# A change to a kernel

A Trainium2 kernel in raw Bass. Each change is traced through the code before it is run; then its result is given, and at the end why.

## The inputs

From the reference program:

~~~python
kernel_name = 'mk_gps_d1_gnn_r8_c30f04'
~~~

The reference program's inputs, by name, type and shape:

~~~text
x: float32 [1250, 512]
src: int32 [20000]
dst: int32 [20000]
L0_gnn_eps: float32 []
L0_gnn_W1: float32 [512, 1024]
L0_gnn_b1: float32 [1024]
L0_gnn_g1: float32 [1024]
L0_gnn_be1: float32 [1024]
L0_gnn_W2: float32 [1024, 512]
L0_gnn_b2: float32 [512]
L0_gnn_g2: float32 [512]
L0_gnn_be2: float32 [512]
L0_mix_Wq: float32 [512, 512]
L0_mix_bq: float32 [512]
L0_mix_Wk: float32 [512, 512]
L0_mix_bk: float32 [512]
L0_mix_Wv: float32 [512, 512]
L0_mix_bv: float32 [512]
L0_mix_Wp: float32 [512, 512]
L0_mix_bp: float32 [512]
L0_ffn_hash_proj: float32 [4, 512, 64]
L0_ffn_W1: float32 [64, 512, 256]
L0_ffn_W2: float32 [64, 256, 512]
~~~

## The kernel

This version passes the check below. Parts that the changes do not touch are left out, as marked.

~~~python
import concourse.bass as bass
from concourse import mybir
from contextlib import ExitStack
import math
F32 = mybir.dt.float32
I32 = mybir.dt.int32
U32 = mybir.dt.uint32
BF16 = mybir.dt.bfloat16
F16 = mybir.dt.float16
F32R = mybir.dt.float32r
ALU = mybir.AluOpType
ACT = mybir.ActivationFunctionType
AX = mybir.AxisListType
N = 1250
NT = 10
D = 512
HID = 1024
NE = 20000
ET = 157
WIN = 28
WMAX, KSLOT = 44, 960
OHG = 4
SPREAD = 15
BATCH = [(0, 1), (1, 3), (3, 6), (6, 10)]
NX, NY = 6, 4
CH = [(0, 418), (418, 416), (834, 416)]
NEXP = 64
CAP = 156
FILL = 10
def rows(i):
    return min(128, N - 128 * i)
def window(t, m):
    a, b = 128 * t, min(128 * (t + m), NE)
    sigma = math.sqrt(128 * m) * N * max(a + b, 256) / (NE * NE)
    return 2 * math.ceil((N * (b * b - a * a) / (NE * NE) + 2 + 6 * sigma) / 2)
# ... lines 36 to 48 left out
GRP = edge_groups()
NG = len(GRP)
def front_schedule():
    due = []
    def at(t, *step):
        due.append((t, len(due), step))
    begin, pair, unit, turn = 12.0, 6.0, 2.7, 1.5
    spent = 0
    at(11.2, "prep", 0)
    at(17.0, "prep", 1)
# ... lines 59 to 67 left out
    for q, (a, b) in enumerate(BATCH):
        at(8.3 + 1.7 * (b - 1) + 0.5, "sq", q)
        at(8.3 + 1.7 * (b - 1) + 0.9, "rr", q)
    for i in range(NT):
        k = begin + pair * i
        xt = k - (3.0 if i else 1.5)
        at(xt - 1.2, "xn", i)
        at(xt, "xt", i)
        at(xt + 1, "xtc", i)
        for q in range(4):
            at(k + pair * q / 8, "kmm", i, q)
            at(k + pair * (1.45 + q / 8), "gmm", i, q)
        at(k + pair / 2 + 0.3, "kadd", i)
        at(k + pair / 2 + 1.2, "kexp", i)
        at(k + pair / 2 + 2.4, "phi", i)
        at(k + pair / 2 + 3.2, "xh", i)
    done = begin + pair * (NT + 0.95)
    at(done + 0.1, "ks")
    at(done + 0.2, "gts")
    at(done + 0.9, "ksc")
# ... lines 88 to 96 left out
    for c in range(3):
        base = first + 10 * turn * c
        for i in range(NT):
            if c == 0:
                at(base + turn * i - 1.7, "xl", i)
            at(base + turn * i - 2.0, "conv", c, i)
            at(base + turn * i, "agg", c, i)
        zb = base + (3.5 if c else 2.5)
# ... lines 105 to 132 left out
GROUPS = [(0, 4), (4, 8), (8, NT)]
ARGMAX = [(0, 3), (3, 6), (6, 8), (8, NT)]
def route_order():
    order = [("lgp", i) for i in range(5)]
    for i in range(NT):
        order += [("lgp", i)] if i >= 5 else []
        order += [("lgt", i), ("lgc", i)]
        order += [("am", q) for q, (_, e) in enumerate(ARGMAX) if e == i + 1]
    for i in range(NT):
        order += [("rt", i), ("xac", i)]
    return order + [("pick",)]
def bank_plan(order):
    filled, plan = [0] * 8, {}
    def fill(key, *banks):
        for b in banks:
            filled[b] += 1
        plan[key] = [(b, filled[b]) for b in banks]
    mix, nb = 0, 0
    for step in order:
        kind = step[0]
# ... lines 153 to 172 left out
        elif kind in ("flag", "z"):
# ... lines 174 to 176 left out
        elif kind in ("m", "p"):
# ... lines 178 to 196 left out
    for step in expert_order():
# ... lines 198 to 200 left out
def expert_order():
    order = [("tr", 0)]
    for r in range(32):
        order += [("tr", r + 1)] if r + 1 < 32 else []
        order.append(("up", r))
        order += [("down", r - 1)] if r >= 2 else []
        order.append(("hid", r))
        order += [("down", 0)] if r == 0 else []
    return order + [("down", 31)]
def gnn_mix_moe(nc, x_in, edg_in, chk_in, wcol_in, low_in, w1g, w2g, wqkvp, hp_in, vec_in, brow_in, cst_in, we_in, out):
    xn_d = nc.dram_tensor("xn_rows", [N, D], F32, kind="Internal").ap()
    xx_d = nc.dram_tensor("xx_rows", [N, D], F32, kind="Internal").ap()
    y_d = nc.dram_tensor("y_rows", [2 * N, D], F32, kind="Internal").ap()
    with ExitStack() as ctx:
        def sb(name, shape, dt=F32):
            return ctx.enter_context(nc.sbuf_tensor(name, shape, dt))
        def sem(name):
            return ctx.enter_context(nc.semaphore("s_" + name))
        mm, transpose = nc.tensor.matmul, nc.tensor.transpose
        V, A, G = nc.vector, nc.scalar, nc.gpsimd
        SPLIT, END = 20240, 44204
        cuts = [0, 5000, 10000, SPLIT, 27896, 32896, 36992, END]
        with ExitStack() as names:
            ROUND = [names.enter_context(nc.sbuf_tensor(f"ROUND_{q}", [128, cuts[q + 1] - cuts[q]], F32R))
                     for q in range(len(cuts) - 1)]
        BIG1 = sb("BIG1", [128, SPLIT])
        BIG2 = sb("BIG2", [128, END - SPLIT])
        def big(first, size):
            return BIG1[:, first:first + size] if first < SPLIT else BIG2[:, first - SPLIT:first - SPLIT + size]
        def rounded(first, size):
            q = max(k for k in range(len(ROUND)) if cuts[k] <= first)
            return ROUND[q][:, first - cuts[q]:first - cuts[q] + size]
        def by(ap, k):
            return ap.rearrange("p (k n) -> p k n", k=k)
        XA = sb("XA", [128, NT, D])
        CST = sb("CST", [128, 743])
        VEC = sb("VEC", [128, 45])
        XG4 = sb("XG4", [128, D])
        KSUM = sb("KSUM", [128, D])
        KVB = sb("KVB", [128, 4, 128])
        KSB = sb("KSB", [128, 4, 128])
        KS32 = sb("KS32", [128, 4, 32])
        EDG = sb("EDG", [128, 2, ET], I32)
        LOROW = sb("LOROW", [1, NG], I32)
        FLAG = sb("FLAG", [1, 4])
        FLAGI = sb("FLAGI", [1, 4], I32)
        EST = sb("EST", [128, 4])
        DC = sb("DC", [128, 2])
        IC = sb("IC", [128, 2], I32)
        ST = sb("ST", [128, NT, 6])
        MV = sb("MV", [128, NT, 2])
        RR = sb("RR", [128, NT])
        NM = sb("NM", [128, NT])
        RP1 = sb("RP1", [128, NT])
        BST = sb("BST", [128, 2, 3, 6])
        BMV = sb("BMV", [128, 2, 8])
        NBQ = sb("NBQ", [128, 4])
        BQ1 = sb("BQ1", [128, 4])
        OPE = sb("OPE", [128, 1])
        EPS = sb("EPS", [128, 1])
        TRIB = sb("TRIB", [128, 128], BF16)
        ONEB = sb("ONEB", [128, 128], BF16)
        TIDX = sb("TIDX", [128, 32], I32)
        SCIDX = sb("SCIDX", [128, 32], I32)
        PS = ctx.enter_context(nc.psum_tensor("PS", [128, 8, 512], F32))
        IDN = CST[:, 0:128]
        TRI = CST[:, 128:256]
        IOTA = CST[:, 256:544]
        BD = CST[:, 544:672]
        VAL = CST[:, 672:682]
        AID = CST[:, 682:702]
        ONE = CST[:, 742:743]
        b1, g1, be1 = VEC[:, 0:8], VEC[:, 8:16], VEC[:, 16:24]
        b2, g2, be2, bq = VEC[:, 24:28], VEC[:, 28:32], VEC[:, 32:36], VEC[:, 36:40]
        bv = VEC[:, 41:45]
        XT0, XN0, AT0, QT0, KK0, TM0, RW0, BR0, OH0 = 0, 10000, 20240, 27896, 32896, 34944, 36992, 41088, 42112
        XT, HTL, HTH = by(big(XT0, 5000), 4), by(rounded(XT0, 5000), 4), by(rounded(XT0 + 5000, 5000), 4)
        HTHf = HTH.bitcast(F32)
        XN, XNL, XNH = by(big(XN0, 5120), NT), by(rounded(XN0, 5120), NT), by(rounded(XN0 + 5120, 5120), NT)
        XNHf, XNLf = XNH.bitcast(F32), XNL.bitcast(F32)
        AT16 = by(big(AT0, 6250).bitcast(F16), NT)
        ATR = [rounded(AT0 + 6400 + 418 * s, 418) for s in range(3)]
        QT = by(big(QT0, 5000), 4)
        QZL, QZH = by(rounded(QT0, 5000), 4), by(rounded(RW0, 5000), 4)
        QZHf = QZH.bitcast(F32)
        GTS = by(big(KK0, 2048), 4)
        TMP = by(big(TM0, 2048), 4)
        WV = by(big(TM0, 2048), 4)
        WK, WQ = by(big(RW0, 2048), 4), by(big(RW0 + 2048, 2048), 4)
        PHI = [TMP[:, 0, :], TMP[:, 2, :], big(KK0, 512), big(KK0 + 512, 512)]
        BK, BP = big(BR0, 512), KSB[:, :, :].rearrange("p r e -> p (r e)")
        KEYOH = by(big(XT0 + 5000, OHG * KSLOT // 2).bitcast(F16), OHG)
        SRCOH = big(XT0 + 7240, OHG * 256).bitcast(F16).rearrange("p (g m w) -> p g m w", g=OHG, m=4)
        KEYF, SMF, NSM = (big(XT0 + 8264 + ET * q, ET) for q in range(3))
        IOTA16 = big(XT0 + 5000 + OHG * KSLOT // 2, NT * WMAX // 2).bitcast(F16)
        DIF = by(big(XT0 + 8884, 512).bitcast(F16), 8)
        WP = by(big(OH0, 2048), 4)
        CHK, WCOL = by(big(KK0, 2 * ET).bitcast(I32), 2), big(KK0 + 3 * ET, ET)
        SELB = big(XT0 + 9868, 128)
        KBI, REL, ORD = (big(XT0 + 9396 + ET * q, ET) for q in range(3))
        FRWi = big(KK0 + 2 * ET, ET)[0:1, :].bitcast(I32)
        ZR = [XG4[:, 0:418], KVB[:, :, :].rearrange("p r e -> p (r e)")[:, 0:418], XG4[:, 0:418]]
        ML, MH = by(rounded(AT0, 2048), 4), by(rounded(AT0 + 2048, 2048), 4)
# ... lines 304 to 314 left out
        HPX = by(big(XT0 + 5000, 1028), 4)
        HP = HPX[:, :, 0:256]
        ZERO = KVB[:, :, :].rearrange("p r e -> p (r e)")
        XNF = XN
        GXW = big(TM0, 512)
        OHW = big(TM0 + 512, 256)
        IOTAW = IOTA[:, 0:250]
        TM2 = by(big(40720, 2048), 4)
        RB = big(42768, 1152)
        RT = big(XT0, 4608)
        LG = big(41232, 2560).rearrange("p (a e) -> p a e", a=4 * NT)
        WIN1, WIN2 = (big(43792 + 160 * q, 160).rearrange("p (i a b) -> p i a b", i=NT, a=4) for q in range(2))
        IOTB, REV = big(44112, 32).bitcast(BF16), big(44144, 32).bitcast(BF16)
        AHL = big(44176, 20).bitcast(BF16)
        AHI, ALO = AHL[:, 0:20], AHL[:, 20:40]
        S1 = big(18316, 1924)
        off = [0]
        def scr(n):
            off[0] += n
            return S1[:, off[0] - n:off[0]]
        IOTAQ = scr(64).bitcast(F16)
        BEFORE = scr(16).rearrange("p (a b) -> p a b", a=4)
        SAME = scr(20)
        MX, IR, RANK = scr(40), scr(40), scr(40)
        PICK = scr(80).rearrange("p (i k h) -> p i k h", i=NT, k=2)
        REST = scr(20)
        SEL = scr(10).bitcast(BF16)
        SELI, ODDI = scr(20).bitcast(I32), scr(20).bitcast(I32)
        ODD, SIGN, BASE, PAIR = scr(20), scr(20), scr(20), scr(20)
        RAW, POSf, QS = scr(20), scr(20), scr(20)
        NM2, RSTD, VHX = scr(NT), scr(32), scr(32)
        BSX = scr(12).rearrange("p (j a) -> p j a", j=2)
        MVX = scr(4).rearrange("p (j a) -> p j a", j=2)
        SHX, NWT = scr(2).bitcast(I32), scr(2)
        FIRST = scr(1)
        QP = scr(10).bitcast(F16)
        OHS = scr(320).bitcast(BF16).rearrange("p (i e) -> p i e", i=NT)
        EQB = scr(768).bitcast(BF16).rearrange("p (a e) -> p a e", e=NEXP)
        OHE = RT[:, 0:640].bitcast(BF16).rearrange("p (i k e) -> p i k e", i=NT, k=2)
        PRD = RT[:, 640:1920].rearrange("p (i k e) -> p i k e", i=NT, k=2)
        LQ = RT[:, 1920:3200].bitcast(BF16).rearrange("p (a q) -> p a q", a=20)
        RP, RPH, RPL = (RT[:, 3200 + 320 * q:3520 + 320 * q].bitcast(BF16).rearrange("p (a r) -> p a r", a=20)
                        for q in range(3))
        VIDX = RT[:, 4200:4264].rearrange("p (a r) -> p a r", a=2)
        XG = [TM2[:, 0, :], TM2[:, 1, :], TM2[:, 2, :], XG4[:, :], big(4608, D), big(5120, D)]
        HG = S1[:, 900:1412].rearrange("p (s d) -> p s d", s=2)
        HT = TM2[:, 3, :].rearrange("p (s d) -> p s d", s=2)
        XTT = [a[:, :, :].rearrange("p r e -> p (r e)") for a in (KSB, KVB)]
        YS = [RB[:, 0:512], RB[:, 512:1024], KSUM[:, :], big(4096, D)]
        YL = big(6028, 10240).rearrange("p (i a d) -> p i a d", i=NT, a=2)
        yv = y_d.rearrange("(t a) d -> t a d", a=2)
        ring = [big(q, 2048) for q in [6028, 8076, 14220, 16268, 10124, 12172, *range(20240, 38673, 2048)]]
        ring += [XA[:, 4 * q:4 * q + 4, :].rearrange("p i d -> p (i d)") for q in range(2)]
        ring += [big(0, 2048), big(2048, 2048)]
        NR = len(ring)
        NPR = NR // 2
        HALVED = [NPR, 31]
        def slot(e):
            return e if e < NR else slot(2 * ((e - NR) // 2) + (e - NR) % 2)
        order = front_schedule()
        plan = bank_plan(order)
        ro = expert_order()
        def at_of(key):
            return plan[key][0]
        full = [sem(f"full{b}") for b in range(8)]
        moved = [sem(f"moved{b}") for b in range(8)]
# ... lines 381 to 383 left out
        sd_w = {n: sem("d_w" + n) for n in "kvqp"}
        sd_we = [sem(f"d_we{q}") for q in range(NPR)]
        sd_half, sd_xx, sd_xal = sem("d_half"), sem("d_xx"), sem("d_xal")
# ... lines 387 to 391 left out
            sem(n) for n in ("pool", "key", "dif", "oh", "soa", "sod", "koh", "st", "sq", "rr", "xn", "xh", "xl", "res0",
                             "kr", "ke", "phi", "ksum", "g", "ope", "qr", "qe", "q", "atr",
                             "agg", "hth", "htl", "qz", "qzl", "kvt", "mh"))
        (s_link, s_w1h, s_w1s, s_w2s, s_nv, s_ns, s_nb, s_relu, s_h1h, s_h1s, s_xst, s_rstd, s_nm, s_sel, s_par, s_lgz, s_ohs, s_lq,
         s_tidx, s_res, s_most) = (
            sem(n) for n in ("link", "w1h", "w1s", "w2s", "nv", "ns", "nb", "relu", "h1h", "h1s", "xst", "rstd", "nm", "sel",
                             "par", "lgz", "ohs", "lq", "tidx", "res", "most"))
# ... lines 399 to 403 left out
        EX = big(20240, 2048)
# ... lines 405 to 410 left out
        IT, IS = big(26640, 1)[0:M2, :].bitcast(I32), big(26641, 1)[0:M2, :].bitcast(I32)
        DSTC, SRCC = EDG[:, 1, :], EDG[:, 0, :]
        NKEY = {"key": 1, "bad": 2, "flag": 3}
        TILES = [0] + [t + m for t, m, _ in GRP]
        SRC_ON_ACT = [g % 3 != 0 for g in range(NG)]
        def stored(sems, last, n):
            return [(sems[q % n], 16 * (q // n + 1)) for q in range(max(0, last - n + 1), last + 1)]
        def conv_free(j):
            if j % NT == NT - 1:
                b, use = plan["agg", j // NT][3]
                return full[b], use
            return s_agg, (j // NT) * (NT - 1) + j % NT + 1
        def end_of_experts(eng):
            eng.wait_ge(s_res, 1)
            b, use = at_of(("down", 31))
            eng.wait_ge(full[b], use)
            for sm, value in stored(sd_ys, 31, NY):
                eng.wait_ge(sm, value)
        def tensor(pe):
            def products(o, ah, al, bh, bl, first, last):
                mm(o, ah, bh, start=first, stop=False)
                mm(o, ah, bl, start=False, stop=False)
                return mm(o, al, bh, start=False, stop=last)
            def bank(key):
                b, use = at_of(key)
                if use > 1:
                    pe.wait_ge(moved[b], use - 1)
                return b, use
            for step in order:
                kind = step[0]
                if kind == "xt":
                    i, n = step[1], rows(step[1])
                    if i == 0:
                        pe.wait_ge(sd_cst, 16)
                    pe.wait_ge(s_xn, i + 1)
                    b, use = bank(step)
                    for k in range(4):
                        ins = transpose(PS[:, b, 128 * k:128 * k + n], XN[0:n, i, 128 * k:128 * k + 128], IDN[0:n, 0:n])
                    ins.then_inc(full[b], 1)
                elif kind == "kmm":
                    i, k = step[1:]
                    n, cs, (b, use) = rows(i), slice(128 * i, 128 * i + rows(i)), at_of(("k", i))
                    if k == 0:
                        bx, ux = at_of(("xt", i))
                        pe.wait_ge(moved[bx], ux)
                        if i == 0:
                            pe.wait_ge(sd_w["k"], 16)
                        bank(("k", i))
                    ins = mm(PS[0:n, b, :], XT[:, k, cs], WK[:, k, :], start=(k == 0), stop=(k == 3))
                    if k == 3:
                        ins.then_inc(full[b], 1)
                elif kind == "gmm":
                    i, k = step[1:]
                    n = rows(i)
                    if k == 0:
                        pe.wait_ge(s_phi, i + 1)
                    ins = mm(PS[:, 4 + k, :], XN[0:n, i, 128 * k:128 * k + 128], PHI[i % 4][0:n, :], start=(i == 0),
                             stop=(i == NT - 1))
                    if i == NT - 1:
                        b, use = plan["gts"][k]
                        ins.then_inc(full[b], 1)
                    elif k == 3:
                        ins.then_inc(s_g, 1)
                elif kind == "ks":
                    b, use = bank(step)
                    pe.wait_ge(s_ksum, NT)
                    mm(PS[:, b, :], KVB[:, 0, :], KSUM[:, :], start=True, stop=True).then_inc(full[b], 1)
                    b, use = plan[step][1]
# ... lines 479 to 494 left out
                    ins.then_inc(full[b], 1)
                elif kind == "qmm":
                    r, c, k = step[1:]
                    (o, w), (b, use) = CH[c], at_of(("q", r, c))
                    f = slice(128 * r, 128 * r + 128)
                    if k == 0:
                        if r == 0 and c == 0:
                            pe.wait_ge(sd_w["q"], 16)
                        bank(("q", r, c))
                    ins = mm(PS[:, b, 0:w], WQ[:, k, f], XT[:, k, o:o + w], start=(k == 0), stop=(k == 3))
                    if k == 3:
                        ins.then_inc(full[b], 1)
                elif kind == "z":
# ... lines 508 to 520 left out
                elif kind == "agg":
                    c, i = step[1:]
                    n, (o, w) = rows(i), CH[c]
                    j = NT * c + i
                    pe.wait_ge(s_atr, j + 1)
                    if c == 0:
                        pe.wait_ge(s_xl, i + 1)
                    for f4 in range(4):
                        b, use = plan["agg", c][f4]
                        f = slice(128 * f4, 128 * f4 + 128)
# ... lines 531 to 595 left out
            def rows_of_x(f):
                pe.wait_ge(s_res0, NT)
                for g, (a, e) in enumerate(GROUPS):
                    b, use = bank(("xat", f, g))
                    for i in range(a, e):
                        ins = transpose(PS[:, b, 128 * (i - a):128 * (i - a) + rows(i)], XA[0:rows(i), i, 128 * f:128 * f + 128],
                                        IDN[0:rows(i), 0:rows(i)])
                    ins.then_inc(full[b], 1)
# ... lines 604 to 718 left out
        def vector(dve):
            done = [0]
            def link(ins):
                done[0] += 1
                ins.then_inc(s_link, 1)
                dve.wait_ge(s_link, done[0])
# ... lines 725 to 729 left out
            for step in order:
# ... lines 731 to 821 left out
                                    ALU.add).then_inc(moved[b], 1)
                elif kind == "qphi":
                    r, c = step[1:]
                    o, w = CH[c]
                    dve.wait_ge(s_qe, 4 * c + r + 1)
                    V.tensor_tensor(QT[:, r, o:o + w], QT[:, r, o:o + w], TMP[:, 2 * (r % 2) + 1, 0:w],
                                    ALU.max).then_inc(s_q, 1)
                elif kind == "xl":
                    i, n = step[1], rows(step[1])
                    dve.wait_ge(s_xh, i + 1)
                    if i < NT - 1:
                        dve.wait_ge(s_g, i + 1)
                    else:
                        b, use = plan["gts"][3]
                        dve.wait_ge(full[b], use)
                    V.tensor_tensor(XNL[0:n, i, :], XN[0:n, i, :], XNHf[0:n, i, :], ALU.subtract).then_inc(s_xl, 1)
                elif kind == "zr":
                    c = step[1]
                    b, use = at_of(("z", c))
                    dve.wait_ge(full[b], use)
                    if c == 2:
                        for bb, ub in plan["zb", 0]:
                            dve.wait_ge(full[bb], ub)
                    V.reciprocal(ZR[c][:, 0:CH[c][1]], PS[:, b, 0:CH[c][1]]).then_inc(moved[b], 1)
                elif kind == "flagd":
                    b, use = at_of(("flag",))
# ... lines 848 to 858 left out
                elif kind == "qzl":
# ... lines 860 to 862 left out
                    V.tensor_tensor(QZL[:, r, o:o + w], QT[:, r, o:o + w], QZHf[:, r, o:o + w],
                                    ALU.subtract).then_inc(s_qzl, 1)
                elif kind == "ht":
                    f, c = step[1:]
                    (b, use), (o, w) = plan["agg", c][f], CH[c]
                    dve.wait_ge(s_ope, 3)
                    dve.wait_ge(full[b], use)
                    V.scalar_tensor_tensor(XT[:, f, o:o + w], XT[:, f, o:o + w], OPE[:, 0:1], PS[:, b, 0:w], ALU.mult,
                                           ALU.add).then_inc(moved[b], 1)
                elif kind == "htl":
# ... lines 873 to 875 left out
                    V.tensor_tensor(HTL[:, f, o:o + w], XT[:, f, o:o + w], HTHf[:, f, o:o + w],
                                    ALU.subtract).then_inc(s_htl, 1)
                elif kind == "kvd":
                    b, use = at_of(("kvt",))
# ... lines 880 to 895 left out
                elif kind == "ml":
                    r, (b, use) = step[1], at_of(("m", step[1]))
                    dve.wait_ge(s_mh, r + 1)
                    V.tensor_tensor(ML[:, r, :], PS[:, b, :], MHf[:, r, :], ALU.subtract).then_inc(moved[b], 1)
                elif kind == "pa":
                    i, n, (b, use) = step[1], rows(step[1]), at_of(("p", step[1]))
                    dve.wait_ge(full[b], use)
                    V.scalar_tensor_tensor(XA[0:n, i, :], XA[0:n, i, :], RP1[0:n, i:i + 1], PS[0:n, b, :], ALU.mult,
                                           ALU.add).then_inc(moved[b], 1)
                elif kind == "w1l":
                    t = step[1]
                    dve.wait_ge(s_w1h, t + 1)
                    V.tensor_tensor(W1L[:, t, :], W1[:, t, :], W1Hf[:, t, :], ALU.subtract).then_inc(s_w1s, 1)
            def residual(i):
                n, (b, use) = rows(i), at_of(("p", i))
                dve.wait_ge(moved[b], use)
                V.scalar_tensor_tensor(XA[0:n, i, :], XA[0:n, i, :], NM[0:n, i:i + 1], BP[0:n, :], ALU.add,
                                       ALU.add).then_inc(s_res0, 1)
# ... lines 914 to 942 left out
            def add_x(f):
                for g, (a, e) in enumerate(GROUPS):
                    o, w = 128 * a, min(128 * e, N) - 128 * a
                    b, use = at_of(("xat", f, g))
                    dve.wait_ge(full[b], use)
                    dve.wait_ge(s_relu, 9 + f if f < 3 else 12 + g)
                    V.tensor_tensor(H2[:, f, o:o + w], H2[:, f, o:o + w], PS[:, b, 0:w], ALU.add).then_inc(moved[b], 1)
# ... lines 950 to 1048 left out
            def spread(p):
                for j in range(2):
                    r = 2 * p + j
                    dve.wait_ge(sd_xg[r % NX], 16 * (r // NX + 1))
                    V.bn_stats(BSX[:, j, :], XG[r % NX]).then_inc(s_xst, 1)
                    dve.wait_ge(s_xst, r + 1)
                    ins = V.bn_aggr(MVX[:, j, :], BSX[:, j, :])
                link(ins)
                link(V.tensor_scalar(VHX[:, 2 * p:2 * p + 2], MVX[:, :, 1], 1e-5, 0.5, ALU.add, ALU.mult))
            def root(p):
                v, y = VHX[:, 2 * p:2 * p + 2], RSTD[:, 2 * p:2 * p + 2]
                link(V.tensor_scalar(SHX, v.bitcast(I32), 1, None, ALU.arith_shift_right))
                link(V.tensor_scalar(y.bitcast(I32), SHX, -1.0, float(0x5f3759df - 2 ** 22 - 2 ** 31), ALU.mult, ALU.add))
                for q in range(3):
                    link(V.tensor_tensor(NWT, y, y, ALU.mult))
                    link(V.tensor_tensor(NWT, NWT, v, ALU.mult))
                    ins = V.scalar_tensor_tensor(y, NWT, 1.5, y, ALU.subtract, ALU.mult)
                    if q < 2:
                        link(ins)
                ins.then_inc(s_rstd, 1)
# ... lines 1069 to 1103 left out
        def scalar(act):
            act.dma_start(CST[:, :], cst_in[:, 0:743]).then_inc(sd_cst, 16)
            act.dma_start(WK, wqkvp[0].rearrange("(k p) n -> p k n", p=128)).then_inc(sd_w["k"], 16)
            act.dma_start(VEC[:, :], vec_in[:, :]).then_inc(sd_vec, 16)
            act.dma_start(BK, brow_in[:, 0:512]).then_inc(sd_brow, 16)
            act.dma_start(BP, brow_in[:, 512:1024]).then_inc(sd_brow, 16)
            act.dma_start(SELB, cst_in[:, 743:871]).then_inc(sd_brow, 16)
            act.dma_start(WQ, wqkvp[2].rearrange("(k p) n -> p k n", p=128)).then_inc(sd_w["q"], 16)
            act.dma_start(WP, wqkvp[3].rearrange("(k p) n -> p k n", p=128)).then_inc(sd_w["p"], 16)
            for step in order:
                kind = step[0]
                if kind == "sq":
# ... lines 1116 to 1120 left out
                elif kind == "xn":
                    i, n = step[1], rows(step[1])
                    act.wait_ge(s_rr, 1 + sum(i >= b for _, b in BATCH[:-1]))
                    A.activation(XN[0:n, i, :], XA[0:n, i, :], ACT.Identity, bias=NM[0:n, i:i + 1],
                                 scale=RR[0:n, i:i + 1]).then_inc(s_xn, 1)
                elif kind == "xtc":
                    i, n, (b, use) = step[1], rows(step[1]), at_of(("xt", step[1]))
                    act.wait_ge(full[b], use)
                    pv = PS[:, b, :].rearrange("p (k n) -> p k n", k=4)[:, :, 0:n]
                    A.copy(XT[:, :, 128 * i:128 * i + n], pv).then_inc(moved[b], 1)
                elif kind == "xh":
                    i, n = step[1], rows(step[1])
                    act.wait_ge(s_xn, i + 1)
                    A.copy(XNH[0:n, i, :], XN[0:n, i, :]).then_inc(s_xh, 1)
                elif kind == "oh" and SRC_ON_ACT[step[1]]:
                    g, (t0, m, w) = step[1], GRP[step[1]]
# ... lines 1137 to 1161 left out
                elif kind == "gts":
                    for k in range(4):
                        b, use = plan["gts"][k]
                        act.wait_ge(full[b], use)
                        if k == 0:
                            act.wait_ge(s_ksum, NT)
                        A.copy(GTS[:, k, :], PS[:, b, :]).then_inc(moved[b], 1)
                elif kind == "qact":
                    r, c = step[1:]
                    (o, w), (b, use) = CH[c], at_of(("q", r, c))
                    e1 = TMP[:, 2 * (r % 2) + 1, 0:w]
                    m = 4 * c + r
                    if m < 2:
                        act.wait_ge(s_phi, NT)
                        act.wait_ge(s_ope, 3)
                    else:
# ... lines 1178 to 1211 left out
            def norm(t, m, buf):
                act.wait_ge(s_nv, t + 1)
                A.activation(m[:, 3:4], m[:, 2:3], ACT.Sqrt).then_inc(s_ns, 1)
                act.wait_ge(s_nb, t + 1)
                for a, e in GROUPS if t == 11 else [(0, NT)]:
                    part = buf[:, 128 * a:min(128 * e, N)]
                    A.activation(part, part, ACT.Relu, bias=m[:, 7:8], scale=m[:, 5:6]).then_inc(s_relu, 1)
# ... lines 1219 to 1281 left out
        def gpsimd(pool):
# ... lines 1283 to 1287 left out
            for step in order:
                kind = step[0]
                if kind == "phi":
                    i, n = step[1], rows(step[1])
                    u = PHI[i % 4][0:n, :]
                    pool.wait_ge(s_phi, i + 1)
                    if i == 0:
                        G.tensor_copy(KSUM[:, :], u).then_inc(s_ksum, 1)
                    else:
                        pool.wait_ge(s_ksum, i)
                        G.tensor_tensor(KSUM[0:n, :], KSUM[0:n, :], u, ALU.add).then_inc(s_ksum, 1)
                elif kind == "wide":
                    pool.wait_ge(s_key, NKEY["flag"])
                    far = pool.value_load(FLAGI[0:1, 0:1], min_val=0, max_val=2000)
                    with pool.If(far >= WIN):
                        wide_pool(pool)
            b, use = at_of(("m", 3))
            pool.wait_ge(full[b], use)
            G.memset(ZERO, 0.0).then_inc(s_pool, 1)
            G.memset(XG4[:, 128:512], 0.0)
# ... lines 1308 to 1311 left out
            def gather_pair(r):
                G.indirect_dma_start(out=XG[r % NX], out_offset=None, in_=xx_d[:, :],
                                     in_offset=bass.IndirectOffsetOnAxis(ap=TIDX[:, r:r + 1], axis=0),
                                     bounds_check=N - 1, oob_is_err=False).then_inc(sd_xg[r % NX], 16)
            def scatter_pair(r):
                b, use = at_of(("down", r))
                pool.wait_ge(moved[b], use)
                G.indirect_dma_start(out=y_d[:, :], out_offset=bass.IndirectOffsetOnAxis(ap=SCIDX[:, r:r + 1], axis=0),
                                     in_=YS[r % NY], in_offset=None, bounds_check=2 * N - 1,
                                     oob_is_err=False).then_inc(sd_ys[r % NY], 16)
            step = [0]
            def chain(ins):
                step[0] += 1
                ins.then_inc(s_par, 1)
                pool.wait_ge(s_par, step[0])
# ... lines 1327 to 1356 left out
        def sync(sp):
            def load_expert(e):
                sp.dma_start(ring[slot(e)], we_in[e]).then_inc(sd_we[e // 2 % NPR], 16)
            def load_half(e, h):
                sp.dma_start(ring[slot(e)][:, 1024 * h:1024 * h + 1024],
                             we_in[e][:, 1024 * h:1024 * h + 1024]).then_inc(sd_we[e // 2 % NPR] if h else sd_half, 16)
# ... lines 1363 to 1365 left out
            for i in range(NT):
                n = rows(i)
                sp.dma_start(XA[0:n, i, :], x_in[128 * i:128 * i + n, :]).then_inc(sd_row[i], 16)
                if i == 2:
                    sp.dma_start(LOROW[:, :], low_in[:, 0:NG]).then_inc(sd_edg, 16)
                    sp.dma_start(FRWi, low_in[:, NG:NG + ET]).then_inc(sd_edg, 16)
            sp.wait_ge(s_q, 12)
            sp.dma_start(WV, wqkvp[1].rearrange("(k p) n -> p k n", p=128)).then_inc(sd_w["v"], 16)
            sp.wait_ge(s_key, NKEY["flag"])
            for b, use in plan["agg", 2]:
                sp.wait_ge(full[b], use)
            far = sp.value_load(FLAGI[0:1, 0:1], min_val=0, max_val=2000)
# ... lines 1378 to 1432 left out
            def link(ins):
                n[0] += 1
                ins.then_inc(ra["dve"], 1)
                eng.wait_ge(ra["dve"], n[0])
# ... lines 1437 to 1463 left out
        def wide_sp(eng):
            for i in range(NT):
                m = rows(i)
                eng.wait_ge(ra["x"], i + 1)
                eng.dma_start(xn_d[128 * i:128 * i + m, :], XNF[0:m, i, :]).then_inc(ra["s"], 16)
            eng.wait_ge(ra["s"], 16 * NT)
            eng.wait_ge(ra["end"], 1)
        def wide_pool(eng):
            eng.wait_ge(ra["s"], 16 * NT)
            with eng.Fori(0, ET):
                eng.wait_ge(ra["idx"], 1)
                eng.sem_clear(ra["idx"])
                G.indirect_dma_start(out=GXW, out_offset=None, in_=xn_d[:, :],
                                     in_offset=bass.IndirectOffsetOnAxis(ap=IC[:, 0:1], axis=0)).then_inc(fu["xg"], 16)
                eng.drain().then_inc(ra["row"], 1)
# ... lines 1479 to 1500 left out
        def take(eng, name, value):
            eng.wait_ge(fu[name], value)
            eng.sem_clear(fu[name])
        def full_dve(eng):
            n = [0]
            def link(ins):
                n[0] += 1
                ins.then_inc(fu["dve"], 1)
                eng.wait_ge(fu["dve"], n[0])
# ... lines 1510 to 1553 left out
        def full_pool(eng):
            with eng.Fori(0, NEXP):
                take(eng, "idx", 1)
                G.indirect_dma_start(out=XG[0][0:M2, :], out_offset=None, in_=xx_d[:, :],
                                     in_offset=bass.IndirectOffsetOnAxis(ap=IT, axis=0)).then_inc(fu["xg"], 16)
                eng.drain().then_inc(fu["row"], 1)
                take(eng, "yc", 1)
                G.indirect_dma_start(out=y_d[:, :], out_offset=bass.IndirectOffsetOnAxis(ap=IS, axis=0),
                                     in_=YS[0][0:M2, :], in_offset=None, bounds_check=2 * N - 1,
                                     oob_is_err=False).then_inc(fu["ys"], 16)
                eng.drain().then_inc(fu["sc"], 1)
        def full_sp(eng):
            with eng.Fori(0, NEXP) as e:
                take(eng, "load", 1)
                eng.dma_start(EX[:, :], we_in[bass.ds(e, 1), :, :].rearrange("a p n -> (a p) n")).then_inc(fu["w"], 16)
            take(eng, "end", 1)
        def full_act(eng):
            with eng.Fori(0, NEXP):
                take(eng, "gelu", 1)
                A.activation(HT[:, 0, 0:2 * M2], PS[:, 2, 0:2 * M2], ACT.Gelu).then_inc(fu["hid"], 1)
# ... lines 1574 to 1619 left out
def kernel(**inputs):
# ... lines 1621 to 1625 left out
    def tiles(a):
        return a.reshape(ET, 128).T
# ... lines 1628 to 1639 left out
    def cols(a):
        return a.reshape(-1, 128).T
# ... lines 1642 to 1658 left out
    ins, args = {}, []
    for name, a in arrays.items():
        a = np.ascontiguousarray(a)
        ins[f"in_{name}"] = a
        args.append(nc.dram_tensor(f"in_{name}", a.shape, _mybir.dt.from_np(a.dtype), kind="ExternalInput").ap())
    out = nc.dram_tensor("out_0", (N, D), _mybir.dt.float32, kind="ExternalOutput").ap()
# ... lines 1665 to 1668 left out
~~~

## The check

Each version is built for the chip and then run in the instruction-level simulator with its race detector on. The run must end, and the outputs must be finite and agree with the reference within bounds. A version can fail by a data race, a semaphore race, a deadlock, NaN or inf, wrong values, a read of memory that it has not written, or a refusal by the build. The simulator fills memory that was never written with NaN and refuses most reads of bytes that still belong to an earlier tile. The race detector takes semaphore waits and drains, with what follows from them, as order. Queue order serves between TensorE's matmuls and transposes, except in the row-tile case below; on another engine it does not order a compute instruction's write after an earlier compute instruction's read, whatever the distance. It also counts as data races, when nothing orders them, two engines on one PSUM bank and 32-partition quadrant, reads included; two matmuls from different row tiles of one tiling mode into one bank and quadrant; and two Pool instructions in which different Q7 cores both read or both write the same 16 partitions, the cores being counted from each operand's start partition. A wait on an engine's compute instruction covers its earlier compute instructions. Most reads of SBUF or PSUM bytes last written under another tensor's name are refused, padding included.

## Change 1, to the kernel above

~~~diff
--- before.py
+++ after.py
@@ -24,6 +24,7 @@
 BATCH = [(0, 1), (1, 3), (3, 6), (6, 10)]
 NX, NY = 6, 4
 CH = [(0, 418), (418, 416), (834, 416)]
+QCH = [(0, 512), (512, 512), (1024, 226)]
 NEXP = 64
 CAP = 156
 FILL = 10
@@ -52,7 +53,7 @@
     due = []
     def at(t, *step):
         due.append((t, len(due), step))
-    begin, pair, unit, turn = 12.0, 6.0, 2.7, 1.5
+    begin, pair, unit, turn = 14.0, 6.0, 2.4, 1.5
     spent = 0
     at(11.2, "prep", 0)
     at(17.0, "prep", 1)
@@ -68,20 +69,27 @@
     for q, (a, b) in enumerate(BATCH):
         at(8.3 + 1.7 * (b - 1) + 0.5, "sq", q)
         at(8.3 + 1.7 * (b - 1) + 0.9, "rr", q)
+    for k in range(4):
+        at(8.85 + 0.01 * k, "wkh", k)
+        at(9 + 0.01 * k, "wkl", k)
+        at(12 + 0.01 * k, "wq", k)
     for i in range(NT):
         k = begin + pair * i
-        xt = k - (3.0 if i else 1.5)
-        at(xt - 1.2, "xn", i)
+        xt = k - (4.2 if i else 2.5)
+        at(xt - (1.2 if i < NT - 1 else 6), "xn", i)
         at(xt, "xt", i)
-        at(xt + 1, "xtc", i)
+        at(xt + 1, "xth", i)
+        at(xt + 1.7, "xtl", i)
+        at(k + 0.1, "xh", i)
+        at(k + 0.8, "xl", i)
         for q in range(4):
             at(k + pair * q / 8, "kmm", i, q)
-            at(k + pair * (1.45 + q / 8), "gmm", i, q)
+            at(k + pair * (1.7 + q / 8), "gmm", i, q)
         at(k + pair / 2 + 0.3, "kadd", i)
         at(k + pair / 2 + 1.2, "kexp", i)
         at(k + pair / 2 + 2.4, "phi", i)
-        at(k + pair / 2 + 3.2, "xh", i)
-    done = begin + pair * (NT + 0.95)
+        at(k + pair / 2 + 3.0, "ph", i)
+    done = begin + pair * (NT + 1.2)
     at(done + 0.1, "ks")
     at(done + 0.2, "gts")
     at(done + 0.9, "ksc")
@@ -97,8 +105,6 @@
     for c in range(3):
         base = first + 10 * turn * c
         for i in range(NT):
-            if c == 0:
-                at(base + turn * i - 1.7, "xl", i)
             at(base + turn * i - 2.0, "conv", c, i)
             at(base + turn * i, "agg", c, i)
         zb = base + (3.5 if c else 2.5)
@@ -219,7 +225,7 @@
         mm, transpose = nc.tensor.matmul, nc.tensor.transpose
         V, A, G = nc.vector, nc.scalar, nc.gpsimd
         SPLIT, END = 20240, 44204
-        cuts = [0, 5000, 10000, SPLIT, 27896, 32896, 36992, END]
+        cuts = [0, 5000, 10000, SPLIT, 27896, 32896, 36992, END, END + NT * D]
         with ExitStack() as names:
             ROUND = [names.enter_context(nc.sbuf_tensor(f"ROUND_{q}", [128, cuts[q + 1] - cuts[q]], F32R))
                      for q in range(len(cuts) - 1)]
@@ -275,7 +281,8 @@
         bv = VEC[:, 41:45]
         XT0, XN0, AT0, QT0, KK0, TM0, RW0, BR0, OH0 = 0, 10000, 20240, 27896, 32896, 34944, 36992, 41088, 42112
         XT, HTL, HTH = by(big(XT0, 5000), 4), by(rounded(XT0, 5000), 4), by(rounded(XT0 + 5000, 5000), 4)
-        HTHf = HTH.bitcast(F32)
+        HTHf, XTH = HTH.bitcast(F32), HTL
+        XTHf = XTH.bitcast(F32)
         XN, XNL, XNH = by(big(XN0, 5120), NT), by(rounded(XN0, 5120), NT), by(rounded(XN0 + 5120, 5120), NT)
         XNHf, XNLf = XNH.bitcast(F32), XNL.bitcast(F32)
         AT16 = by(big(AT0, 6250).bitcast(F16), NT)
@@ -288,6 +295,9 @@
         WV = by(big(TM0, 2048), 4)
         WK, WQ = by(big(RW0, 2048), 4), by(big(RW0 + 2048, 2048), 4)
         PHI = [TMP[:, 0, :], TMP[:, 2, :], big(KK0, 512), big(KK0 + 512, 512)]
+        PHIL = [rounded(q, 512) for q in (TM0, TM0 + 1024, KK0, KK0 + 512)]
+        PHIH = [rounded(QT0 + 2048 + 512 * q, 512) for q in range(4)]
+        WKL, WQL, WKH, WQH = (by(rounded(q, 2048), 4) for q in (RW0, RW0 + 2048, QT0, OH0))
         BK, BP = big(BR0, 512), KSB[:, :, :].rearrange("p r e -> p (r e)")
         KEYOH = by(big(XT0 + 5000, OHG * KSLOT // 2).bitcast(F16), OHG)
         SRCOH = big(XT0 + 7240, OHG * 256).bitcast(F16).rearrange("p (g m w) -> p g m w", g=OHG, m=4)
@@ -363,6 +373,11 @@
         YS = [RB[:, 0:512], RB[:, 512:1024], KSUM[:, :], big(4096, D)]
         YL = big(6028, 10240).rearrange("p (i a d) -> p i a d", i=NT, a=2)
         yv = y_d.rearrange("(t a) d -> t a d", a=2)
+        def low_part(i, flat):
+            if i < 8:
+                return flat[:, 512 * i:512 * i + 512].rearrange("p (k n) -> p k n", k=4)
+            return flat[:, 4096:5000].rearrange("p (k n) -> p k n", k=4)[:, :, 128 * (i - 8):128 * (i - 8) + rows(i)]
+        XLR, XLF = rounded(END, NT * D), XA[:, :, :].rearrange("p i d -> p (i d)")
         ring = [big(q, 2048) for q in [6028, 8076, 14220, 16268, 10124, 12172, *range(20240, 38673, 2048)]]
         ring += [XA[:, 4 * q:4 * q + 4, :].rearrange("p i d -> p (i d)") for q in range(2)]
         ring += [big(0, 2048), big(2048, 2048)]
@@ -392,6 +407,7 @@
             sem(n) for n in ("pool", "key", "dif", "oh", "soa", "sod", "koh", "st", "sq", "rr", "xn", "xh", "xl", "res0",
                              "kr", "ke", "phi", "ksum", "g", "ope", "qr", "qe", "q", "atr",
                              "agg", "hth", "htl", "qz", "qzl", "kvt", "mh"))
+        s_xth, s_xtr, s_wh, s_wl, s_ph, s_pl = (sem(n) for n in ("xth", "xtr", "wh", "wl", "ph", "pl"))
         (s_link, s_w1h, s_w1s, s_w2s, s_nv, s_ns, s_nb, s_relu, s_h1h, s_h1s, s_xst, s_rstd, s_nm, s_sel, s_par, s_lgz, s_ohs, s_lq,
          s_tidx, s_res, s_most) = (
             sem(n) for n in ("link", "w1h", "w1s", "w2s", "nv", "ns", "nb", "relu", "h1h", "h1s", "xst", "rstd", "nm", "sel",
@@ -453,19 +469,22 @@
                     if k == 0:
                         bx, ux = at_of(("xt", i))
                         pe.wait_ge(moved[bx], ux)
-                        if i == 0:
-                            pe.wait_ge(sd_w["k"], 16)
                         bank(("k", i))
-                    ins = mm(PS[0:n, b, :], XT[:, k, cs], WK[:, k, :], start=(k == 0), stop=(k == 3))
+                    if i == 0:
+                        pe.wait_ge(s_wl, k + 1)
+                    ins = products(PS[0:n, b, :], XTH[:, k, cs], low_part(i, XLR)[:, k, :], WKH[:, k, :], WKL[:, k, :],
+                                   k == 0, k == 3)
                     if k == 3:
                         ins.then_inc(full[b], 1)
                 elif kind == "gmm":
                     i, k = step[1:]
                     n = rows(i)
                     if k == 0:
-                        pe.wait_ge(s_phi, i + 1)
-                    ins = mm(PS[:, 4 + k, :], XN[0:n, i, 128 * k:128 * k + 128], PHI[i % 4][0:n, :], start=(i == 0),
-                             stop=(i == NT - 1))
+                        pe.wait_ge(s_pl, i + 1)
+                        pe.wait_ge(s_xl, i + 1)
+                    f = slice(128 * k, 128 * k + 128)
+                    ins = products(PS[:, 4 + k, :], XNH[0:n, i, f], XNL[0:n, i, f], PHIH[i % 4][0:n, :], PHIL[i % 4][0:n, :],
+                                   i == 0, i == NT - 1)
                     if i == NT - 1:
                         b, use = plan["gts"][k]
                         ins.then_inc(full[b], 1)
@@ -495,13 +514,17 @@
                     ins.then_inc(full[b], 1)
                 elif kind == "qmm":
                     r, c, k = step[1:]
-                    (o, w), (b, use) = CH[c], at_of(("q", r, c))
+                    (o, w), (b, use) = QCH[c], at_of(("q", r, c))
                     f = slice(128 * r, 128 * r + 128)
                     if k == 0:
                         if r == 0 and c == 0:
-                            pe.wait_ge(sd_w["q"], 16)
+                            pe.wait_ge(s_wl, 8)
                         bank(("q", r, c))
-                    ins = mm(PS[:, b, 0:w], WQ[:, k, f], XT[:, k, o:o + w], start=(k == 0), stop=(k == 3))
+                    if c < 2:
+                        xl = XLR[:, 0:4096].rearrange("p (i k n) -> p i k n", i=8, k=4)[:, 4 * c:4 * c + 4, k, :]
+                    else:
+                        xl = XLR[:, 4096 + w * k:4096 + w * k + w]
+                    ins = products(PS[:, b, 0:w], WQH[:, k, f], WQL[:, k, f], XTH[:, k, o:o + w], xl, k == 0, k == 3)
                     if k == 3:
                         ins.then_inc(full[b], 1)
                 elif kind == "z":
@@ -523,8 +546,6 @@
                     n, (o, w) = rows(i), CH[c]
                     j = NT * c + i
                     pe.wait_ge(s_atr, j + 1)
-                    if c == 0:
-                        pe.wait_ge(s_xl, i + 1)
                     for f4 in range(4):
                         b, use = plan["agg", c][f4]
                         f = slice(128 * f4, 128 * f4 + 128)
@@ -822,19 +843,17 @@
                                     ALU.add).then_inc(moved[b], 1)
                 elif kind == "qphi":
                     r, c = step[1:]
-                    o, w = CH[c]
+                    o, w = QCH[c]
                     dve.wait_ge(s_qe, 4 * c + r + 1)
                     V.tensor_tensor(QT[:, r, o:o + w], QT[:, r, o:o + w], TMP[:, 2 * (r % 2) + 1, 0:w],
                                     ALU.max).then_inc(s_q, 1)
-                elif kind == "xl":
-                    i, n = step[1], rows(step[1])
-                    dve.wait_ge(s_xh, i + 1)
-                    if i < NT - 1:
-                        dve.wait_ge(s_g, i + 1)
-                    else:
-                        b, use = plan["gts"][3]
-                        dve.wait_ge(full[b], use)
-                    V.tensor_tensor(XNL[0:n, i, :], XN[0:n, i, :], XNHf[0:n, i, :], ALU.subtract).then_inc(s_xl, 1)
+                elif kind == "xtl":
+                    i, n, (b, use) = step[1], rows(step[1]), at_of(("xt", step[1]))
+                    dve.wait_ge(s_xth, i + 1)
+                    if i == 8:
+                        dve.wait_ge(s_xn, NT)
+                    pv = PS[:, b, :].rearrange("p (k n) -> p k n", k=4)[:, :, 0:n]
+                    V.tensor_tensor(low_part(i, XLR), pv, XTHf[:, :, 128 * i:128 * i + n], ALU.subtract).then_inc(moved[b], 1)
                 elif kind == "zr":
                     c = step[1]
                     b, use = at_of(("z", c))
@@ -866,6 +885,7 @@
                     f, c = step[1:]
                     (b, use), (o, w) = plan["agg", c][f], CH[c]
                     dve.wait_ge(s_ope, 3)
+                    dve.wait_ge(s_xtr, 9)
                     dve.wait_ge(full[b], use)
                     V.scalar_tensor_tensor(XT[:, f, o:o + w], XT[:, f, o:o + w], OPE[:, 0:1], PS[:, b, 0:w], ALU.mult,
                                            ALU.add).then_inc(moved[b], 1)
@@ -899,6 +919,8 @@
                     V.tensor_tensor(ML[:, r, :], PS[:, b, :], MHf[:, r, :], ALU.subtract).then_inc(moved[b], 1)
                 elif kind == "pa":
                     i, n, (b, use) = step[1], rows(step[1]), at_of(("p", step[1]))
+                    if i == 0:
+                        dve.wait_ge(sd_xal, 32)
                     dve.wait_ge(full[b], use)
                     V.scalar_tensor_tensor(XA[0:n, i, :], XA[0:n, i, :], RP1[0:n, i:i + 1], PS[0:n, b, :], ALU.mult,
                                            ALU.add).then_inc(moved[b], 1)
@@ -1109,7 +1131,6 @@
             act.dma_start(BP, brow_in[:, 512:1024]).then_inc(sd_brow, 16)
             act.dma_start(SELB, cst_in[:, 743:871]).then_inc(sd_brow, 16)
             act.dma_start(WQ, wqkvp[2].rearrange("(k p) n -> p k n", p=128)).then_inc(sd_w["q"], 16)
-            act.dma_start(WP, wqkvp[3].rearrange("(k p) n -> p k n", p=128)).then_inc(sd_w["p"], 16)
             for step in order:
                 kind = step[0]
                 if kind == "sq":
@@ -1123,11 +1144,18 @@
                     act.wait_ge(s_rr, 1 + sum(i >= b for _, b in BATCH[:-1]))
                     A.activation(XN[0:n, i, :], XA[0:n, i, :], ACT.Identity, bias=NM[0:n, i:i + 1],
                                  scale=RR[0:n, i:i + 1]).then_inc(s_xn, 1)
-                elif kind == "xtc":
+                elif kind == "xth":
                     i, n, (b, use) = step[1], rows(step[1]), at_of(("xt", step[1]))
                     act.wait_ge(full[b], use)
                     pv = PS[:, b, :].rearrange("p (k n) -> p k n", k=4)[:, :, 0:n]
-                    A.copy(XT[:, :, 128 * i:128 * i + n], pv).then_inc(moved[b], 1)
+                    A.copy(XTH[:, :, 128 * i:128 * i + n], pv).then_inc(s_xth, 1)
+                elif kind == "wkh":
+                    act.wait_ge(sd_w["k"], 16)
+                    A.copy(WKH[:, step[1], :], WK[:, step[1], :]).then_inc(s_wh, 1)
+                elif kind == "ph":
+                    i, n = step[1], rows(step[1])
+                    act.wait_ge(s_phi, i + 1)
+                    A.copy(PHIH[i % 4][0:n, :], PHI[i % 4][0:n, :]).then_inc(s_ph, 1)
                 elif kind == "xh":
                     i, n = step[1], rows(step[1])
                     act.wait_ge(s_xn, i + 1)
@@ -1168,7 +1196,7 @@
                         A.copy(GTS[:, k, :], PS[:, b, :]).then_inc(moved[b], 1)
                 elif kind == "qact":
                     r, c = step[1:]
-                    (o, w), (b, use) = CH[c], at_of(("q", r, c))
+                    (o, w), (b, use) = QCH[c], at_of(("q", r, c))
                     e1 = TMP[:, 2 * (r % 2) + 1, 0:w]
                     m = 4 * c + r
                     if m < 2:
@@ -1296,6 +1324,34 @@
                     else:
                         pool.wait_ge(s_ksum, i)
                         G.tensor_tensor(KSUM[0:n, :], KSUM[0:n, :], u, ALU.add).then_inc(s_ksum, 1)
+                    pool.wait_ge(s_ksum, i + 1)
+                    pool.wait_ge(s_ph, i + 1)
+                    G.tensor_tensor(PHIL[i % 4][0:n, :], u, PHIH[i % 4].bitcast(F32)[0:n, :], ALU.subtract).then_inc(s_pl, 1)
+                elif kind == "wkl":
+                    k = step[1]
+                    pool.wait_ge(s_wh, k + 1)
+                    G.tensor_tensor(WKL[:, k, :], WK[:, k, :], WKH.bitcast(F32)[:, k, :], ALU.subtract).then_inc(s_wl, 1)
+                elif kind == "wq":
+                    k = step[1]
+                    if k == 0:
+                        pool.wait_ge(sd_w["q"], 16)
+                        pool.wait_ge(s_wh, 4)
+                    G.tensor_copy(WQH[:, k, :], WQ[:, k, :]).then_inc(s_wh, 1)
+                    pool.wait_ge(s_wh, 5 + k)
+                    G.tensor_tensor(WQL[:, k, :], WQ[:, k, :], WQH.bitcast(F32)[:, k, :], ALU.subtract).then_inc(s_wl, 1)
+                elif kind == "xl":
+                    i, n, (b, use) = step[1], rows(step[1]), at_of(("xt", step[1]))
+                    pool.wait_ge(s_xh, i + 1)
+                    pool.wait_ge(full[b], use)
+                    G.tensor_tensor(XNL[0:n, i, :], XN[0:n, i, :], XNHf[0:n, i, :], ALU.subtract).then_inc(s_xl, 1)
+                elif kind == "ks":
+                    b, use = at_of(("q", 3, 2))
+                    pool.wait_ge(full[b], use)
+                    for i in range(9):
+                        n = 128 if i < 8 else 226
+                        xs = slice(128 * i, 128 * i + n)
+                        lo = low_part(i, XLF) if i < 8 else by(XLF[:, 4096:5000], 4)
+                        G.tensor_tensor(XT[:, :, xs], XTHf[:, :, xs], lo, ALU.add).then_inc(s_xtr, 1)
                 elif kind == "wide":
                     pool.wait_ge(s_key, NKEY["flag"])
                     far = pool.value_load(FLAGI[0:1, 0:1], min_val=0, max_val=2000)
@@ -1371,6 +1427,10 @@
                     sp.dma_start(FRWi, low_in[:, NG:NG + ET]).then_inc(sd_edg, 16)
             sp.wait_ge(s_q, 12)
             sp.dma_start(WV, wqkvp[1].rearrange("(k p) n -> p k n", p=128)).then_inc(sd_w["v"], 16)
+            sp.dma_start(WP, wqkvp[3].rearrange("(k p) n -> p k n", p=128)).then_inc(sd_w["p"], 16)
+            sp.wait_ge(s_xtr, 9)
+            sp.dma_start(XA[:, 0:9, :], x_in[0:1152, :].rearrange("(i p) d -> p i d", p=128)).then_inc(sd_xal, 16)
+            sp.dma_start(XA[0:N - 1152, 9, :], x_in[1152:N, :]).then_inc(sd_xal, 16)
             sp.wait_ge(s_key, NKEY["flag"])
             for b, use in plan["agg", 2]:
                 sp.wait_ge(full[b], use)
~~~

### Trace

1. Inventory, in diff order.
- `QCH` gives three q chunks: 512, 512, 226 columns.
- The schedule gets new times and the steps "wkh", "wkl", "wq", "xth", "xtl", "ph"; "xh" and "xl" move earlier.
- `cuts` gains `END + NT * D`, so a `ROUND_7` of 5120 words appears after END.
- `XTH` is `HTL` (`ROUND_0`), with `XTHf` its F32 bitcast. `PHIL`, `PHIH`, `WKL`, `WQL`, `WKH`, `WQH` are F32R views.
- `low_part`, `XLR` (`ROUND_7`) and `XLF` (`XA`) are new, with six new semaphores.
- TensorE: kmm, gmm, qmm become three products each.
- DVE: "xtl" added, "xl" removed; ht waits `s_xtr`, pa waits `sd_xal`.
- ScalarE: "xth", "wkh", "ph" added; the WP load leaves its queue.
- Pool: PHIL, WKL, WQH, WQL, XNL, and a "ks" step that rebuilds XT.
- SP: WP load moved, and two reloads of XA added.

2. Layout. Is `ROUND_7` on the bytes of `XA`? The ROUND tensors are allocated first and their stack closes; then BIG1, BIG2 and XA are allocated in turn. `ROUND_0` to `ROUND_6` span 44204 words, as BIG1 and BIG2 do, and the next tensor is XA with 10*512 = 5120 words. `ROUND_7` has the same size. The two views share bytes, as the pair `XLR, XLF` intends. They remain two tensors: `ROUND_7` and `XA`. SBUF does not grow.

3. View bounds. TM0 = 34944 lies in `ROUND_5` (32896 to 36992), as do KK0 and its PHIL slots. QT0 = 27896 opens `ROUND_4`: WKH takes 2048 words, PHIH the next 2048 of 5000. WQH at 42112 ends at 44160, below 44204. `low_part` for i = 0 is words 0 to 512, for i = 7 words 3584 to 4096; i = 8 and i = 9 share 4096 to 5000, as 4 by 226, with columns 0 to 128 and 128 to 226. All inside.

4. The K weights. ScalarE waits `sd_w["k"]` and writes WKH[k], raising `s_wh` to 1..4. Pool waits `s_wh` k+1 and subtracts in place into WKL over WK. For wq, k = 0 waits `s_wh` 4, then Pool makes 5..8, so the values have one order. `s_wl` reaches 8 after the last WQL; kmm waits k+1 at i = 0, and qmm waits 8. WK is read under BIG2, which the DMA wrote, and WKH through `WKH.bitcast`, the name ScalarE wrote. These close.

5. The transposed x. For i = 0, PE raises full, ScalarE copies PSUM to XTH and raises `s_xth`, DVE waits `s_xth` 1, reads the same bank and raises moved. The two readers are ordered, so no bank collision follows. kmm waits `moved[bx]`, which comes after both. Does the write of XLR tile i strike XA rows still needed? "xn" i reads XA[i], PE transposes its result, and XLR i follows full, so it comes after. At i = 8 words 4096 to 5000 cover XA tiles 8 and 9; `dve.wait_ge(s_xn, NT)` covers tile 9. Its "xn" is scheduled at k9 - 10.2 and "xtl" 8 at k8 - 2.5 = k9 - 8.5, so there is no cycle in the printed times.

6. XNL overwrites XN. Pool waits `s_xh` i+1 and `full` of ("xt", i): the copy has read XN and the transposes too. gmm now reads XNH and XNL after `s_xl` i+1, which replaces the wait removed from agg. `s_pl` covers PHIH by way of `s_ph`. Reuse of PHI slots rests on lines that are left out; no claim there.

7. Region reuse. WP lands on WQH after `s_q` 12, which follows every qmm. QT chunk writes cover WKH and PHIH; the printed gts step has ScalarE wait for the last gmm groups on all four banks before qact in time order. `TMP[:, 1]` and `TMP[:, 3]` hold 512 columns, enough for QCH. This closes as far as printed.

8. Pool "ks". It waits `full` of ("q", 3, 2), so PE has read every XTH and XLR. Then for i = 0:
`lo = low_part(i, XLF) if i < 8 else by(XLF[:, 4096:5000], 4)`
`G.tensor_tensor(XT[:, :, xs], XTHf[:, :, xs], lo, ALU.add)`.
XTHf is a bitcast of `ROUND_0`, last written by ScalarE under that name: good. `lo` is `XA[:, ...]` words 0 to 512. Who wrote those bytes last, and under which name? First the SP load `XA[0:n, i, :]`, under XA. Then "xtl" at i = 0 with `V.tensor_tensor(low_part(i, XLR), ...)`, where `XLR` is `rounded(END, NT * D)`, tensor `ROUND_7`. Nothing printed writes XA between: the SP reload waits `s_xtr` 9, which these very instructions raise.

9. So is the read legal? The check refuses most reads of bytes last written under another tensor's name. Other places in this code read rounded data as F32 by bitcasting the ROUND view (`XTHf`, `XNHf`, `PHIH[i % 4].bitcast(F32)`, `WKH.bitcast(F32)`); here alone the view is the other tensor. A middle trip, i = 4, reads words 2048 to 2560, written by "xtl" 4 under `ROUND_7`. The last, i = 8, reads 4096 to 5000, written by "xtl" 8 and 9 under the same name. Every trip offends, whatever the schedule.

10. After it. ht waits `s_xtr` 9, XT is then read under BIG1, which Pool wrote. The XA reload writes under XA after `s_xtr` 9, and pa waits 32, two DMAs of 16. `sd_xal` is declared in the older code; other uses of it may be in lines left out. None of this precedes step 8.

11. Weighing. The orders traced close by printed waits, save the left-out PHI slot reuse. The fault that is certain is the Pool read of `XLF`, under XA, of bytes that `ROUND_7` wrote last; it lies on the main path, before any output. The forecast is that the simulator refuses that read at the first "ks" addition.

Verdict before the run: it reads memory that it has not written, or goes out of bounds (chance of passing: 14 in 100).

### Result

The version read memory that it had not written, or went out of bounds.

~~~text
RuntimeError: Attempt to read data for sbuf tensor XA (id: 16) accessed memory that's potentially conflicting with
  - ROUND_7 (line 230, 
~~~

## Trying a fix

Steps 8 and 9 found it: `XA` (id 16) is `XLF`, read by Pool's "ks" where "xtl" wrote `ROUND_7` through `XLR`. The repair bitcasts `XLR`. No other printed read repeats the slip. Step 10's open `sd_xal` count is closed too: the reload gets its own semaphore.

~~~diff
--- before.py
+++ after.py
@@ -378,5 +378,6 @@
                 return flat[:, 512 * i:512 * i + 512].rearrange("p (k n) -> p k n", k=4)
             return flat[:, 4096:5000].rearrange("p (k n) -> p k n", k=4)[:, :, 128 * (i - 8):128 * (i - 8) + rows(i)]
-        XLR, XLF = rounded(END, NT * D), XA[:, :, :].rearrange("p i d -> p (i d)")
+        XLR = rounded(END, NT * D)
+        XLF = XLR.bitcast(F32)
         ring = [big(q, 2048) for q in [6028, 8076, 14220, 16268, 10124, 12172, *range(20240, 38673, 2048)]]
         ring += [XA[:, 4 * q:4 * q + 4, :].rearrange("p i d -> p (i d)") for q in range(2)]
@@ -408,5 +409,5 @@
                              "kr", "ke", "phi", "ksum", "g", "ope", "qr", "qe", "q", "atr",
                              "agg", "hth", "htl", "qz", "qzl", "kvt", "mh"))
-        s_xth, s_xtr, s_wh, s_wl, s_ph, s_pl = (sem(n) for n in ("xth", "xtr", "wh", "wl", "ph", "pl"))
+        s_xth, s_xtr, s_wh, s_wl, s_ph, s_pl, sd_xar = (sem(n) for n in ("xth", "xtr", "wh", "wl", "ph", "pl", "d_xar"))
         (s_link, s_w1h, s_w1s, s_w2s, s_nv, s_ns, s_nb, s_relu, s_h1h, s_h1s, s_xst, s_rstd, s_nm, s_sel, s_par, s_lgz, s_ohs, s_lq,
          s_tidx, s_res, s_most) = (
@@ -921,5 +922,5 @@
                     i, n, (b, use) = step[1], rows(step[1]), at_of(("p", step[1]))
                     if i == 0:
-                        dve.wait_ge(sd_xal, 32)
+                        dve.wait_ge(sd_xar, 32)
                     dve.wait_ge(full[b], use)
                     V.scalar_tensor_tensor(XA[0:n, i, :], XA[0:n, i, :], RP1[0:n, i:i + 1], PS[0:n, b, :], ALU.mult,
@@ -1430,6 +1431,6 @@
             sp.dma_start(WP, wqkvp[3].rearrange("(k p) n -> p k n", p=128)).then_inc(sd_w["p"], 16)
             sp.wait_ge(s_xtr, 9)
-            sp.dma_start(XA[:, 0:9, :], x_in[0:1152, :].rearrange("(i p) d -> p i d", p=128)).then_inc(sd_xal, 16)
-            sp.dma_start(XA[0:N - 1152, 9, :], x_in[1152:N, :]).then_inc(sd_xal, 16)
+            sp.dma_start(XA[:, 0:9, :], x_in[0:1152, :].rearrange("(i p) d -> p i d", p=128)).then_inc(sd_xar, 16)
+            sp.dma_start(XA[0:N - 1152, 9, :], x_in[1152:N, :]).then_inc(sd_xar, 16)
             sp.wait_ge(s_key, NKEY["flag"])
             for b, use in plan["agg", 2]:
~~~

`XLF` now names `ROUND_7`, the tensor that "xtl" wrote, over the same 5000 words, so all nine additions read legally and no space is added. The reload then writes `XA` before "pa" reads it. One semaphore more should fit, though the total is not printed. The remaining risk is a fault behind this one: reuse of the PHI slots, or left-out waits that still assume the old chunks or names. Chance of passing: 66 in 100.

The patched version passed the check.

With both edits in, the check finds no fault in the full program. The run does not show that the refused read was the only fault of change 1, because the patch also gave the reload its own semaphore. The `XLF` line changes no byte, instruction or wait, so it only quiets the check. The separate `sd_xar` is a guess at left-out uses of `sd_xal`: no printed line calls for it, and no run tested it alone. It costs one semaphore and gives up no part of the change.

## Why change 1 failed

The check goes by the tensor that last wrote the bytes: most reads must use that tensor or a bitcast of its view, even where two tensors coincide. Before the change the ROUND tensors ended at `END`, so `XA` had no second name, and XT was written and read as itself.

The values were already ordered: Pool waits for `full` of ("q", 3, 2), TensorE's reads come before that, and kmm waits for `moved` from each "xtl". By the printed code only the checker objects to this read; no run on a chip is shown.

The trace in hindsight. Steps 8 and 9 decided it, and they hold.

Step 7 leaned on the order of "gts" before qact in a partly left-out schedule, and step 6 left PHI slot reuse open. The patched version passed the check, which found no fault in those two places. Its run does not settle the `sd_xal` count that step 10 left open, because the reload there uses `sd_xar` instead.

To carry over. When a change lays a second tensor name over existing bytes, list for each read of them the name of the last writer, and read through that writer's tensor, with a bitcast where the type must differ, as `XTHf` does for `XTH`.
